# A change to a kernel

A Trainium2 kernel in raw Bass. Each change is traced through the code before it is run; then its result is given, and at the end why.

## The inputs

From the reference program:

~~~python
kernel_name = 'mk_gnn_ffn_d2_gnn_r8_821e35'
~~~

The reference program's inputs, by name, type and shape:

~~~text
x: float32 [6250, 256]
src: int32 [106250]
dst: int32 [106250]
edge_attr_64: float32 [106250, 64]
L0_gnn_W: float32 [256, 256]
L0_gnn_att_src: float32 [4, 64]
L0_gnn_att_dst: float32 [4, 64]
L0_gnn_bias: float32 [256]
L0_ffn_router_w1: float32 [256, 128]
L0_ffn_router_b1: float32 [128]
L0_ffn_router_w2: float32 [128, 6]
L0_ffn_router_b2: float32 [6]
L0_ffn_expert_w1: float32 [6, 256, 256]
L0_ffn_expert_b1: float32 [6, 256]
L0_ffn_expert_w2: float32 [6, 256, 256]
L0_ffn_expert_b2: float32 [6, 256]
L0_ffn_expert_w3: float32 [6, 256, 256]
L0_ffn_expert_b3: float32 [6, 256]
L1_gnn_W1: float32 [256, 320]
L1_gnn_W2: float32 [256, 256]
L1_gnn_att_l: float32 [1, 256]
L1_gnn_att_r: float32 [1, 256]
L1_gnn_bias: float32 [256]
L1_ffn_Wr: float32 [256, 8]
L1_ffn_br: float32 [8]
L1_ffn_W1: float32 [8, 256, 256]
L1_ffn_b1: float32 [8, 256]
L1_ffn_g1: float32 [8, 256]
L1_ffn_be1: float32 [8, 256]
L1_ffn_m1: float32 [8, 256]
L1_ffn_v1: float32 [8, 256]
L1_ffn_W2: float32 [8, 256, 256]
L1_ffn_b2: float32 [8, 256]
L1_ffn_g2: float32 [8, 256]
L1_ffn_be2: float32 [8, 256]
L1_ffn_m2: float32 [8, 256]
L1_ffn_v2: float32 [8, 256]
L1_ffn_Wo: float32 [8, 256, 256]
L1_ffn_bo: float32 [8, 256]
~~~

## The kernel

This version passes the check below. Parts that the changes do not touch are left out, as marked.

~~~python
from contextlib import ExitStack
import numpy as np
import concourse.bass as bass
from concourse import mybir
F32 = mybir.dt.float32
I32 = mybir.dt.int32
BF16 = mybir.dt.bfloat16
ALU = mybir.AluOpType
ACT = mybir.ActivationFunctionType
AX = mybir.AxisListType
P = 128
N = 6250
D = 256
TN = 125
NT = N // TN
E = 106250
EP = 125
EC = E // EP
C = 4
# ... lines 20 to 22 left out
Q = 2 * C
LOG_UE = 9
EPAD = E + UE
AE = 64
RING = 4
# ... lines 28 to 30 left out
GN = GT * TN
NG = NT // GT
BIG = 1.0e30
# ... lines 34 to 36 left out
HEADS = (4, 1)
SLOPES = (0.2, 0.01)
EXPERTS = (6, 8)
def build(nc, a, out):
    ctx = ExitStack()
    with ctx:
        def sb(name, shape, dt=F32, scope=ctx):
            return scope.enter_context(nc.sbuf_tensor(name, shape, dt))
        sems = {}
        stage = [0]
        def S(name):
            if name not in sems:
                sems[name] = nc.alloc_semaphore(name=f"{name}_{stage[0]}")
            return sems[name]
# ... lines 51 to 55 left out
        def after(eng, name, count):
            if not isinstance(count, int) or count > 0:
                eng.wait_ge(S(name), count)
        def held(eng, name):
            eng.sem_inc(S(name), 1)
        def copy(out_, in_):
            return nc.vector.tensor_scalar(out_, in_, 1.0, None, ALU.mult)
        bank = [ctx.enter_context(nc.psum_tensor(f"bank{k}", [P, 512], F32)) for k in range(8)]
# ... lines 64 to 69 left out
        X = sb("X", [TN, NT, D])
        ident = sb("ident", [P, P])
        iota_n = sb("iota_n", [P, TN])
        nid = sb("nid", [P, NT])
        base = sb("base", [P, NT])
        ones = sb("ones", [P, P])
# ... lines 76 to 87 left out
        mrun = [sb(f"mrun{l}", [TN, NT * HEADS[l]]) for l in (0, 1)]
        ue_bc = sb("ue_bc", [EP, AE])
        with ExitStack() as sc:
# ... lines 91 to 135 left out
            with nc.Block() as block:
# ... lines 137 to 198 left out
                def _(pe):
# ... lines 200 to 203 left out
                    for o in range(2):
                        mm = nc.tensor.matmul(bank[1][0:EP, 0:AE], attl_b[:, o, :], w1a[:, o, :], start=(o == 0), stop=(o == 1))
                    mm.then_inc(S("ue_mm"), 1)
                @block.vector
                def _(v):
# ... lines 209 to 230 left out
                    with v.Fori(0, NT) as t:
                        v.wait_ge(S("bound"), t + 1)
                        nc.vector.tensor_scalar(below[:, :], dstf[:, :], bound[0:EP, bass.ds(t, 1)], 0.0, ALU.is_lt, ALU.add,
                                                accum_out=cnt[:, bass.ds(t + 1, 1)]).then_inc(S("bound"), 1)
                    v.wait_ge(S("bound"), NT + 1)
                    v.sem_inc(S("counts"), 1)
                    v.wait_ge(S("ptr_mm"), 1)
                    k = [0]
                    def step(ins):
                        k[0] += 1
                        ins.then_inc(S("unit_step"), 1)
# ... lines 242 to 266 left out
                    def edge_scores(kk, slot, n):
                        v.wait_ge(S(f"ea_in{slot}"), n)
                        v.wait_ge(S("q_step"), kk * 2) if not isinstance(kk, int) else None
                        nc.vector.tensor_tensor(qp[:, :, :], ea_t[:, slot, :, :], ue_bc[:, :].unsqueeze(1).broadcast_to([EP, EB, AE]),
                                                ALU.mult).then_inc(S("ea_used"), 1)
                        v.wait_ge(S("ea_used"), kk + 1)
                        nc.vector.tensor_reduce(q_t[:, bass.ds(kk * EB, EB)], qp[:, :, :], AX.X, ALU.add).then_inc(S("q_step"), 2)
# ... lines 274 to 278 left out
                    v.sem_inc(S("q_made"), 1)
        def sqrt_stats():
            with nc.Block() as block:
                @block.scalar
                def _(act):
                    nc.scalar.activation(std[:, :], mv[:, :, 1], ACT.Sqrt, bias=eps_ln[0:TN, :]).then_inc(S("std"), 1)
# ... lines 285 to 289 left out
        def x_stats():
            with nc.Block() as block:
                @block.vector
                def _(v):
                    with v.Fori(0, NT // 2) as h:
                        for r in range(2):
                            nc.vector.bn_stats(stats[:, r, :], X[:, bass.ds(h * 2 + r, 1), :].rearrange("p o d -> p (o d)")).then_inc(S("stat"), 1)
# ... lines 297 to 305 left out
        def node_rows(l, acc, sc):
            H = HEADS[l]
            DH = D // H
            W = DH + 1
            NW = H * W + H
# ... lines 311 to 322 left out
            with nc.Block() as block:
                @block.sync
                def _(sp):
                    if l == 0:
                        sp.dma_start(wraw[:, :, 0:D], a["L0_gnn_W"].rearrange("(k p) n -> p k n", p=P)).then_inc(S(p + "w"), 16)
                        for s, name in enumerate(("L0_gnn_att_src", "L0_gnn_att_dst")):
                            sp.dma_start(att[:, s, :], a[name].rearrange("(o h) d -> o (h d)", o=1).broadcast_to([P, D])).then_inc(S(p + "w"), 16)
# ... lines 330 to 334 left out
                    def store(t, r, n):
                        after(sp, p + "T", n)
                        held(sp, p + "T_seen")
                        sp.dma_start(rows_d[l][bass.ds(t * TN, TN), :], T[:, r, 0:H * W]).then_inc(S(p + f"row_out{r}"), 16)
# ... lines 339 to 344 left out
                def _(pe):
                    if l == 1:
                        pe.wait_ge(S(p + "w"), 64)
                        for o in range(2):
                            for k in range(2):
                                mm = nc.tensor.transpose(bank[k][:, o * P:(o + 1) * P], w2raw[:, o, k * P:(k + 1) * P], ident[:, :])
                        for k in range(2):
                            for o in range(2):
                                mm = nc.tensor.matmul(bank[2 + k][:, 0:1], wraw[:, o, k * P:(k + 1) * P], attc[:, o, :],
                                                      start=(o == 0), stop=(o == 1))
                        mm.then_inc(S(p + "w2T"), 1)
                    pe.wait_ge(S(p + "wext"), 1)
                    with pe.Fori(0, NT // 2) as h:
                        for r in range(2):
                            t1 = h * 2 + (r + 1)
                            pe.wait_ge(S(p + "xn"), t1)
                            for k in range(2):
                                mm = nc.tensor.transpose(bank[4 + r][:, k * P:k * P + TN], xn[:, r, k * P:(k + 1) * P], ident[0:TN, 0:TN])
                            mm.then_inc(S(p + "xT"), 1)
                            pe.wait_ge(S(p + "xnT"), t1)
                            for k in range(2):
                                mm = nc.tensor.matmul(bank[6 + r][0:TN, 0:NW], xnT[:, r, k, :], wext[:, k, :], start=(k == 0), stop=(k == 1))
                            mm.then_inc(S(p + "row_mm"), 1)
                @block.scalar
                def _(act):
                    act.wait_ge(S(p + "xT"), 1)
                    with act.Fori(0, NT // 2) as h:
                        for r in range(2):
                            t1 = h * 2 + (r + 1)
                            act.wait_ge(S(p + "xT"), t1)
                            nc.scalar.copy(xnT[:, r, :, :], bank[4 + r][:, 0:2 * P].rearrange("p (k n) -> p k n", k=2)[:, :, 0:TN]).then_inc(S(p + "xnT"), 1)
                @block.vector
                def _(v):
                    if l == 0:
# ... lines 379 to 381 left out
                        for s in range(2):
                            nc.vector.tensor_tensor(prod[:, s, :, :], wraw[:, :, 0:D], att[:, s, :].unsqueeze(1).broadcast_to([P, 2, D]), ALU.mult).then_inc(S(p + "prod"), 1)
                        v.wait_ge(S(p + "prod"), 2)
                        pv = prod[:, :, :, :].rearrange("p s k (h d) -> p s k h d", h=H)
                        for k in range(2):
                            nc.vector.tensor_reduce(wext[:, k, 0:H * W].rearrange("p (h w) -> p h w", h=H)[:, :, DH], pv[:, 0, k, :, :], AX.X, ALU.add)
                            ins = nc.vector.tensor_reduce(wext[:, k, H * W:NW], pv[:, 1, k, :, :], AX.X, ALU.add)
                        ins.then_inc(S(p + "wext"), 1)
                    else:
                        v.wait_ge(S(p + "w2T"), 1)
                        for k in range(2):
                            nc.vector.tensor_copy(wext[:, k, 0:D], bank[k][:, 0:D])
                            nc.vector.tensor_copy(wext[:, k, D:D + 1], bank[2 + k][:, 0:1])
                        nc.vector.tensor_copy(wext[:, :, D + 1:D + 2], attr[:, :, :]).then_inc(S(p + "wext"), 1)
                        nc.vector.memset(acc[:, :], 0.0)
                        nc.vector.memset(mrun[l][:, :], -BIG)
                    for r in range(2):
                        v.sem_inc(S(p + f"row_out{r}"), 16)
                    with v.Fori(0, NT // 2) as h:
                        for r in range(2):
                            t = h * 2 + r
                            nc.vector.tensor_scalar(xn[:, r, :], X[:, bass.ds(t, 1), :].rearrange("p o d -> p (o d)"), mv[:, bass.ds(t, 1), 0:1].rearrange("p o d -> p (o d)"), rstd[:, bass.ds(t, 1)],
                                                    ALU.subtract, ALU.mult).then_inc(S(p + "xn"), 1)
                            v.wait_ge(S(p + "row_mm"), t + 1)
                            v.wait_ge(S(p + f"row_out{r}"), h * 16 + 16)
                            nc.vector.tensor_copy(T[:, r, :], bank[6 + r][0:TN, 0:NW]).then_inc(S(p + "T"), 1)
                            v.wait_ge(S(p + "T"), t + 1)
                            copy(ad[l][:, bass.ds(t * H, H)], T[:, r, H * W:NW])
                            if l == 0:
                                copy(acc[:, bass.ds(t * H * W, H * W)], T[:, r, 0:H * W])
                                nc.vector.tensor_tensor(z[:, bass.ds(t * H, H)], T[:, r, 0:H * W].rearrange("p (h w) -> p h w", h=H)[:, :, DH],
                                                        T[:, r, H * W:NW], ALU.add)
                    if l == 0:
                        nc.vector.memset(stats[:, 0, :], 0.0).then_inc(S(p + "z"), 1)
                        v.wait_ge(S(p + "z"), 1)
                        nc.vector.scalar_tensor_tensor(mrun[l][:, :], z[:, :], SLOPES[l], z[:, :], ALU.mult, ALU.max)
                        nc.vector.memset(acc[:, :].rearrange("p (t w) -> p t w", w=W)[:, :, DH:W], 1.0)
        def attention(l, acc, sc):
            H = HEADS[l]
            DH = D // H
            W = DH + 1
# ... lines 423 to 434 stand in the diff
            NEQ = sb(p + "NEQ", [Q * H, P + 1], F32, sc)
# ... lines 436 to 448 stand in the diff
            le = sb(p + "le", [P, Q, H], F32, sc)
            te = sb(p + "te", [P, Q, H], F32, sc)
            tm = sb(p + "tm", [P, 2, Q, H], F32, sc)
            wt = sb(p + "wt", [P, 2, Q, H], F32, sc)
# ... lines 453 to 461 stand in the diff
                with eng.Fori(0, BODIES - 2) as it:
                    for r in range(RING):
                        slot(it * RING + (RING + r), r)
                for i in range(SU + LAG - RING, SU + LAG):
                    slot(i, i % RING)
            def has(i, lag):
                return not isinstance(i, int) or lag <= i < SU + lag
            def late(i, k):
                return not isinstance(i, int) or i >= k
            def filled(i, r, n):
                if isinstance(i, int):
                    return (i // RING + 1) * n
                return (i - r) * (n // RING) + n
            def filled2(i, r, n):
                if isinstance(i, int):
                    return (i // 2 + 1) * n
                return (i - r % 2) * (n // 2) + n
            with nc.Block() as block:
                @block.sync
                def _(sp):
                    def slot(i, r):
                        if not has(i, 0):
                            return
                        if late(i, RING):
                            after(sp, p + f"rows_in{r}", filled(i - RING, r, 16 * Q))
                            held(sp, p + "rows_seen")
                            after(sp, p + "dloc", i - (RING - 1))
                            held(sp, p + "dloc_seen")
                        if late(i, 2):
# ... lines 491 to 495 left out
                        for u in range(2):
                            s = sp.value_load(unit_i[0:1, bass.ds(i * 4 + 2 * u, 1)], min_val=0, max_val=E)
                            sp.dma_start(pack[:, r, u * C:(u + 1) * C, :],
                                         pack_d[bass.ds(s, UE), :].rearrange("(p c) k -> p c k", p=P)).then_inc(S(p + f"pack_in{r}"), 16)
                            sp.dma_start(drow[:, r % 2, u, :], dst_d[:, bass.ds(s, UE)]).then_inc(S(p + f"drow_in{r % 2}"), 16)
                            if l == 1:
                                sp.dma_start(qe[:, r, u * C:(u + 1) * C],
                                             q_d[bass.ds(s, UE)].rearrange("(p c) -> p c", p=P)).then_inc(S(p + f"q_in{r}"), 16)
                    run(sp, slot)
                @block.gpsimd
                def _(pool):
                    def slot(i, r):
                        if not has(i, 0):
                            return
                        pool.wait_ge(S(p + f"pack_in{r}"), filled(i, r, 32))
                        if late(i, RING):
                            after(pool, p + "summed", i * 2 - 2 * (RING - 1))
                        held(pool, p + "pool_seen")
                        for q in range(Q):
                            nc.gpsimd.indirect_dma_start(G[:, r, q, :], None, rows_d[l],
                                                         bass.IndirectOffsetOnAxis(ap=pack[:, r, q, 0:1], axis=0)).then_inc(S(p + f"rows_in{r}"), 16)
                    run(pool, slot)
                @block.tensor
                def _(pe):
                    def slot(i, r):
                        r1, r2 = (r - 1) % RING, (r - 2) % RING
                        if has(i, 0):
                            pe.wait_ge(S(p + f"drow_in{r % 2}"), filled2(i, r, 32))
                            if late(i, 1):
                                after(pe, p + "mt_abs", i)
                            for u in range(2):
                                mm = nc.tensor.matmul(bank[2 + u][0:TN, :], ones_bf[:, :], drow[:, r % 2, u, :], start=True, stop=True)
                            mm.then_inc(S(p + "spread"), 1)
                        if has(i, 1):
                            pe.wait_ge(S(p + "SEL"), i)
                            held(pe, p + "sel_seen")
                            nc.tensor.transpose(selT_ps[:, 0:QH], SEL[:, :], ident[0:QH, 0:QH])
                            nc.tensor.transpose(selT_ps[:, QH:2 * QH], NEQ[:, 1:P + 1], ident[0:QH, 0:QH]).then_inc(S(p + "selT"), 1)
                            pe.wait_ge(S(p + "RS"), i)
# ... lines 535 to 550 stand in the diff
                        if has(i, 0):
                            pe.wait_ge(S(p + "b"), i + 1)
                            if late(i, 1):
                                after(pe, p + "RUN", i)
# ... lines 555 to 570 stand in the diff
                    def slot(i, r):
                        r1, r2 = (r - 1) % RING, (r - 2) % RING
                        if has(i, 1):
# ... lines 574 to 580 stand in the diff
                            nc.scalar.activation(to, tm[:, r % 2, :, :], ACT.Exp).then_inc(S(p + "w"), 1)
                        if has(i, 0):
                            act.wait_ge(S(p + "spread"), i + 1)
# ... lines 584 to 590 stand in the diff
                            act.wait_ge(S(p + "delta"), i)
                            if late(i, RING):
                                after(act, p + "merged", i - (RING - 1))
# ... lines 594 to 611 stand in the diff
                        r1, r2, r3 = (r - 1) % RING, (r - 2) % RING, (r - 3) % RING
                        cur, one, two, three = (has(i, k) for k in range(4))
                        jm = [tile_of(i - 3, u) for u in range(2)] if three else None
                        jn = [tile_of(i - 1, u) for u in range(2)] if one else None
                        def merge(u):
                            if not three:
                                return
                            if u == 0:
                                v.wait_ge(S(p + "summed"), i * 2 - 4)
                                v.wait_ge(S(p + "c1"), i - 2)
                            if u == 1 or late(i, 4):
                                after(v, p + "acc", (i - 3) * 2 + u)
                            for h in range(H):
                                at = acc[:, bass.ds(jm[u] * HW + h * W, W)]
                                ins = nc.vector.scalar_tensor_tensor(at, at, c1[:, r3, u, h:h + 1], bank[4 + u][0:TN, h * W:(h + 1) * W],
                                                                     ALU.mult, ALU.add)
                            ins.then_inc(S(p + "acc"), 1)
                        def scale(k):
                            if not two:
# ... lines 631 to 655 stand in the diff
                                after(v, p + "selT", i - 1)
                            nc.vector.tensor_tensor(NEQ[:, 1:P], LT[:, 1:P], LT[:, 0:P - 1], ALU.not_equal).then_inc(S(p + "NEQ"), 1)
                        if cur:
                            v.wait_ge(S(p + f"pack_in{r}"), filled(i, r, 32))
                            if late(i, 2):
                                after(v, p + "rowT", i - 1)
                            for u in range(2):
                                ins = nc.vector.tensor_scalar(dloc[:, r % 2, u * C:(u + 1) * C, :],
                                                              pack[:, r, u * C:(u + 1) * C, 1:2].bitcast(F32).broadcast_to([P, C, H]),
                                                              ubase[:, bass.ds(i * 2 + u, 1)], None, ALU.subtract)
                            ins.then_inc(S(p + "dloc"), 1)
# ... lines 667 to 722 stand in the diff
                            if l == 0:
                                nc.vector.tensor_copy(b[:, r % 2, :, :], src_part).then_inc(S(p + "b"), 1)
                            else:
# ... lines 726 to 750 stand in the diff
            DH = D // H
            W = DH + 1
            HW = H * W
            p = f"f{l}_"
            bias = sb(p + "bias", [TN, D], F32, sc)
            den = sb(p + "den", [TN, NT * H], F32, sc)
            y = sb(p + "y", [TN, 2, D], F32, sc)
            with nc.Block() as block:
                @block.sync
                def _(sp):
                    sp.dma_start(bias[:, :], a[f"L{l}_gnn_bias"].rearrange("(o d) -> o d", o=1).broadcast_to([TN, D])).then_inc(S(p + "bias"), 16)
                @block.vector
                def _(v):
                    nc.vector.tensor_scalar(den[:, :], acc[:, :].rearrange("p (t w) -> p t w", w=W)[:, :, DH], 1e-30, None, ALU.max).then_inc(S(p + "den"), 1)
                    v.wait_ge(S(p + "den"), 1)
                    nc.vector.reciprocal(den[:, :], den[:, :]).then_inc(S(p + "den"), 1)
                    v.wait_ge(S(p + "den"), 2)
                    v.wait_ge(S(p + "bias"), 16)
                    with v.Fori(0, NT // 2) as h:
                        for r in range(2):
                            t = h * 2 + r
                            nc.vector.tensor_tensor(y[:, r, :].rearrange("p (h w) -> p h w", h=H),
                                                    acc[:, bass.ds(t * HW, HW)].rearrange("p (h w) -> p h w", h=H)[:, :, 0:DH],
                                                    den[:, bass.ds(t * H, H)].unsqueeze(2).broadcast_to([TN, H, DH]), ALU.mult)
                            nc.vector.tensor_tensor(X[:, bass.ds(t, 1), :].rearrange("p o d -> p (o d)"), X[:, bass.ds(t, 1), :].rearrange("p o d -> p (o d)"),
                                                    bias[:, :], ALU.add).then_inc(S(p + "y"), 1)
                        for r in range(2):
                            t = h * 2 + r
                            xt = X[:, bass.ds(t, 1), :].rearrange("p o d -> p (o d)")
                            v.wait_ge(S(p + "y"), h * 2 + 2)
                            nc.vector.tensor_tensor(xt, xt, y[:, r, :], ALU.add).then_inc(S(p + "x"), 1)
                        for r in range(2):
# ... lines 783 to 785 left out
                            nc.vector.bn_stats(stats[:, r, :], X[:, bass.ds(t, 1), :].rearrange("p o d -> p (o d)")).then_inc(S(p + "s"), 1)
# ... lines 787 to 793 left out
        def experts(l, sc):
            NX = EXPERTS[l]
# ... lines 796 to 804 left out
            NQ = (2, 10)[l]
# ... lines 806 to 811 left out
            before = sb(p + "before", [TN, NX, NX], F32, sc)
# ... lines 813 to 844 left out
            with nc.Block() as block:
                @block.sync
                def _(sp):
# ... lines 848 to 853 left out
                    else:
                        sp.dma_start(bo[:, :], a["L1_ffn_bo"]).then_inc(S(p + "w"), 16)
                        def flush(i, r):
                            if isexp(i):
                                sp.wait_ge(S(p + "group"), i)
                                held(sp, p + "group_seen")
                                sp.dma_start(out_v[:, bass.ds((i - 1) * GT, GT), :], X[:, bass.ds((i - 1) * GT, GT), :]).then_inc(S("out_done"), 16)
# ... lines 861 to 869 left out
                def _(pe):
                    pe.wait_ge(S(p + "w"), 16 * 7)
                    pe.wait_ge(S(p + "sw"), 16 * (NQ + (4, 2)[l]))
                    for k in range(2):
                        mm = nc.tensor.transpose(bank[0][:, k * P:k * P + NQ * NX], tab_r[:, k * P:(k + 1) * P], ident[0:NQ * NX, 0:NQ * NX])
                    mm.then_inc(S(p + "tab_mm"), 1)
                    pe.wait_ge(S(p + "small"), 1)
                    def slot(i, r):
                        g = 1 - r
                        def prep(k):
                            if not isprep(i):
                                return
                            if k == 0:
# ... lines 883 to 885 left out
                                for u in range(GT):
                                    for kk in range(2):
                                        mm = nc.tensor.transpose(bank[6][:, kk * 256 + u * TN:kk * 256 + (u + 1) * TN], xn[:, u, kk * P:(kk + 1) * P],
                                                                 ident[0:TN, 0:TN])
                                mm.then_inc(S(p + "xT"), 1)
                            if k == 1:
                                pe.wait_ge(S(p + "xnT"), i + 1)
                                if l == 0:
                                    for kk in range(2):
                                        mm = nc.tensor.matmul(bank[7][:, 0:GN], wr[:, kk, :], xnT[:, r, kk, :], start=(kk == 0), stop=(kk == 1))
                                    mm.then_inc(S(p + "rh_mm"), 1)
                            if k == 2:
                                if l == 0:
                                    pe.wait_ge(S(p + "rhT"), i + 1)
                                    for u in range(GT):
                                        mm = nc.tensor.matmul(bank[7][0:TN, 256 + u * 16:256 + u * 16 + NX], rhT[:, u * TN:(u + 1) * TN], wr2[:, :],
                                                              start=True, stop=True)
                                else:
                                    for u in range(GT):
                                        for kk in range(2):
                                            mm = nc.tensor.matmul(bank[7][0:TN, 256 + u * 16:256 + u * 16 + NX], xnT[:, r, kk, u * TN:(u + 1) * TN],
                                                                  wr[:, kk, :], start=(kk == 0), stop=(kk == 1))
                                mm.then_inc(S(p + "lg_mm"), 1)
                            if k == 4:
                                pe.wait_ge(S(p + "cw"), i + 1)
                                for u in range(GT):
                                    mm = nc.tensor.transpose(bank[7][0:NX, u * P:u * P + TN], cw[:, r, u, :], ident[0:TN, 0:TN])
                                mm.then_inc(S(p + "cwT_mm"), 1)
                            if k == 5:
                                pe.wait_ge(S(p + "cwT"), i + 1)
                                for u in range(GT):
                                    mm = nc.tensor.matmul(bank[6][0:TN, u * 256:u * 256 + D], cwT[:, u, :], bo[:, :], start=True, stop=True)
                                mm.then_inc(S(p + "b3_mm"), 1)
                        def layer1(e):
# ... lines 920 to 923 left out
                            for m in range(2):
                                for kk in range(2):
                                    mm = nc.tensor.matmul(bank[m][:, 0:GN], w1[:, kk, e, m * P:(m + 1) * P], xnT[:, g, kk, :], start=(kk == 0), stop=(kk == 1))
                            mm.then_inc(S(p + "h1_mm"), 1)
                        def layer2(e):
# ... lines 929 to 933 left out
                            for m in range(2):
                                for kk in range(2):
                                    mm = nc.tensor.matmul(bank[2 + m][:, 0:GN], w2[:, kk, e, m * P:(m + 1) * P], h1[:, kk, :], start=(kk == 0), stop=(kk == 1))
                            mm.then_inc(S(p + "h2_mm"), 1)
                        def layer3(e):
# ... lines 939 to 943 left out
                            for u in range(GT):
                                for kk in range(2):
                                    mm = nc.tensor.matmul(bank[4 + u][0:TN, 0:D], h2[:, e % 2, kk, u * TN:(u + 1) * TN], w3[:, kk, e, :],
# ... lines 947 to 960 left out
                def _(act):
# ... lines 962 to 978 left out
                    if l == 1:
                        for q in range(2):
                            ins = nc.scalar.activation(sc_c[:, q, :, :], tab[:, :, 5 * q + 4, :], ACT.Sqrt, bias=eps_bn[:, :])
                        ins.then_inc(S(p + "bn_std"), 1)
                    act.wait_ge(S(p + "small"), 1)
                    def slot(i, r):
# ... lines 985 to 1002 left out
                        def relu(e, q):
# ... lines 1004 to 1011 left out
                            for m in range(2):
                                if l == 0:
                                    ins = nc.scalar.activation(dst[:, m, :], bank[2 * q + m][:, 0:GN], ACT.Relu, bias=tab[:, m, q, e:e + 1])
                                else:
                                    ins = nc.scalar.activation(dst[:, m, :], bank[2 * q + m][:, 0:GN], ACT.Relu, bias=bi_c[:, q, m, e:e + 1],
                                                               scale=sc_c[:, q, m, e:e + 1])
# ... lines 1018 to 1156 left out
~~~

## The check

Each version is built for the chip and then run in the instruction-level simulator with its race detector on. The run must end, and the outputs must be finite and agree with the reference within bounds. A version can fail by a data race, a semaphore race, a deadlock, NaN or inf, wrong values, a read of memory that it has not written, or a refusal by the build. The simulator fills memory that was never written with NaN and refuses most reads of bytes that still belong to an earlier tile. The race detector takes semaphore waits and drains, with what follows from them, as order. Queue order serves between TensorE's matmuls and transposes, except in the row-tile case below; on another engine it does not order a compute instruction's write after an earlier compute instruction's read, whatever the distance. It also counts as data races, when nothing orders them, two engines on one PSUM bank and 32-partition quadrant, reads included; two matmuls from different row tiles of one tiling mode into one bank and quadrant; and two Pool instructions in which different Q7 cores both read or both write the same 16 partitions, the cores being counted from each operand's start partition. A wait on an engine's compute instruction covers its earlier compute instructions. Most reads of SBUF or PSUM bytes last written under another tensor's name are refused, padding included.

## Change 1, to the kernel above

~~~diff
--- before.py
+++ after.py
@@ -423,12 +423,16 @@
             HW = H * W
             slope = SLOPES[l]
             p = f"g{l}_"
+            XE_LAST = 1
             pack = sb(p + "pack", [P, RING, Q, 2], I32, sc)
             drow = sb(p + "drow", [2, 2, 2, UE], BF16, sc)
             qe = sb(p + "qe", [P, RING, Q], F32, sc)
             G = sb(p + "G", [P, RING, Q, HW], F32, sc)
-            M = sb(p + "M", [P, RING, Q, TN], F32, sc)
-            MT = sb(p + "MT", [TN, 2, 2, C, P], F32, sc)
+            MR = 4 if l == 0 else 2
+            M = sb(p + "M", [P, MR, Q, TN], F32, sc)
+            MB = sb(p + "MB", [P, RING, Q, TN], BF16, sc)
+            MT = sb(p + "MT", [TN, 2, 2, C, P], BF16, sc)
+            mt_d = sb(p + "mt_d", [TN, 2, C, P], F32, sc)
             dloc = sb(p + "dloc", [P, 2, Q, H], F32, sc)
             b = sb(p + "b", [P, 2, Q, H], F32, sc)
             LT = sb(p + "LT", [Q * H, P], F32, sc)
@@ -436,13 +440,22 @@
             FB = sb(p + "FB", [Q * H, P], F32, sc)
             RUN = sb(p + "RUN", [Q * H, P], F32, sc)
             SEL = sb(p + "SEL", [Q * H, P], F32, sc)
-            RS = sb(p + "RS", [P, 2, Q, H], F32, sc)
+            RS = sb(p + "RS", [P, 4, Q, H], BF16, sc)
+            RS_r = sb(p + "RS_r", [P, Q, H], F32, sc)
+            sm = sb(p + "sm", [TN, Q, H], F32, sc)
+            adb = sb(p + "adb", [TN, NT, 3, H], BF16, sc)
+            adr = sb(p + "adr", [TN, NT, H], F32, sc)
+            rhs = sb(p + "rhs", [TN, 2, 2, 3, H], BF16, sc)
+            old = sb(p + "old", [TN, 2, H], F32, sc)
+            mnew = sb(p + "mnew", [TN, 2, H], F32, sc)
+            mres = sb(p + "mres", [TN, 2, H], F32, sc)
+            XS = sb(p + "XS", [P, Q, 2, H], F32, sc)
             gone = sb(p + "gone", [TN, Q, H], F32, sc)
             top = sb(p + "top", [TN, Q, H], F32, sc)
             amax = sb(p + "amax", [TN, 2, H], F32, sc)
             zn = sb(p + "zn", [TN, 2, H], F32, sc)
             mloc = sb(p + "mloc", [TN, 2, H], F32, sc)
-            rhs2 = sb(p + "rhs2", [TN, 2, 2, H], F32, sc)
+            adn = sb(p + "adn", [TN, 2, H], F32, sc)
             delta = sb(p + "delta", [TN, 2, H], F32, sc)
             c1 = sb(p + "c1", [TN, RING, 2, H], F32, sc)
             ze = sb(p + "ze", [P, Q, H], F32, sc)
@@ -453,9 +466,9 @@
             QH = Q * H
             adl, mr = ad[l], mrun[l]
             rowT_ps = bank[0][0:QH, 0:2 * P]
-            V_ps = bank[6][0:TN, 0:2 * QH]
+            V_ps = bank[6][0:TN, 0:4 * QH]
             selT_ps = bank[1][:, 0:2 * QH]
-            Xe_ps = bank[7][:, 0:2 * QH]
+            Xe_ps = bank[7][:, 0:6 * QH]
             def run(eng, slot):
                 for i in range(RING):
                     slot(i, i)
@@ -535,16 +548,18 @@
                             if late(i, 2):
                                 after(pe, p + "top", i - 1)
                             for q in range(Q):
-                                mm = nc.tensor.matmul(V_ps[:, q * 2 * H:(q + 1) * 2 * H], M[:, r1, q, :], RS[:, :, q, :], start=True, stop=True)
+                                mm = nc.tensor.matmul(V_ps[:, q * 4 * H:(q + 1) * 4 * H], MB[:, r1, q, :], RS[:, :, q, :], start=True, stop=True)
                             mm.then_inc(S(p + "V"), 1)
                         def sums(u):
                             if not has(i, 2):
                                 return
                             pe.wait_ge(S(p + "scaled"), i * 2 - (3 - u))
+                            if l == 0:
+                                pe.wait_ge(S(p + "M"), i - 1)
                             if late(i, 3):
                                 after(pe, p + "acc", i * 2 - (5 - u))
                             for q in range(u * C, (u + 1) * C):
-                                mm = nc.tensor.matmul(bank[4 + u][0:TN, 0:HW], M[:, r2, q, :], G[:, r2, q, :],
+                                mm = nc.tensor.matmul(bank[4 + u][0:TN, 0:HW], M[:, r2 % MR, q, :], G[:, r2, q, :],
                                                       start=(q % C == 0), stop=(q % C == C - 1))
                             mm.then_inc(S(p + "summed"), 1)
                         sums(0)
@@ -555,16 +570,19 @@
                             held(pe, p + "b_seen")
                             nc.tensor.transpose(rowT_ps[:, 0:P], b[:, r % 2, :, :].rearrange("p q h -> p (q h)"), ident[:, :])
                             nc.tensor.transpose(rowT_ps[:, P:2 * P], dloc[:, r % 2, :, :].rearrange("p q h -> p (q h)"), ident[:, :]).then_inc(S(p + "rowT"), 1)
+                        if XE_LAST:
+                            sums(1)
                         if has(i, 1):
-                            pe.wait_ge(S(p + "rhs2"), i)
+                            pe.wait_ge(S(p + "rhs"), i)
                             pe.wait_ge(S(p + "MT"), i)
                             if late(i, 2):
-                                after(pe, p + "te", i - 1)
+                                after(pe, p + "XS", i - 1)
                             for q in range(Q):
-                                mm = nc.tensor.matmul(Xe_ps[:, q * 2 * H:(q + 1) * 2 * H], MT[:, r1 % 2, q // C, q % C, :],
-                                                      rhs2[:, q // C, :, :], start=True, stop=True)
+                                mm = nc.tensor.matmul(Xe_ps[:, q * 6 * H:(q + 1) * 6 * H], MT[:, r1 % 2, q // C, q % C, :],
+                                                      rhs[:, q // C, :, :, :], start=True, stop=True)
                             mm.then_inc(S(p + "Xe"), 1)
-                        sums(1)
+                        if XE_LAST == 0:
+                            sums(1)
                     run(pe, slot)
                 @block.scalar
                 def _(act):
@@ -574,7 +592,7 @@
                             act.wait_ge(S(p + "selT"), i)
                             if late(i, 2):
                                 after(act, p + "V", i - 1)
-                            nc.scalar.copy(RS[:, :, :, :].rearrange("p k q h -> p (k q h)"), selT_ps).then_inc(S(p + "RS"), 1)
+                            nc.scalar.copy(RS[:, 0:4:3, :, :].rearrange("p k q h -> p k (q h)"), selT_ps.rearrange("p (k n) -> p k n", k=2)).then_inc(S(p + "RS_hi"), 1)
                         if has(i, 2):
                             act.wait_ge(S(p + "tm"), i - 1)
                             to = wt[:, r % 2, :, :] if l == 1 else G[:, r2, :, :].rearrange("p q (h w) -> p q h w", h=H)[:, :, :, DH]
@@ -584,7 +602,7 @@
                             if late(i, 2):
                                 after(act, p + "Xe", i - 1)
                             for u in range(2):
-                                ins = nc.scalar.activation(MT[:, r % 2, u, :, :], bank[2 + u][0:TN, :].rearrange("p (e c) -> p c e", c=C), ACT.Abs,
+                                ins = nc.scalar.activation(mt_d[:, u, :, :], bank[2 + u][0:TN, :].rearrange("p (e c) -> p c e", c=C), ACT.Abs,
                                                            bias=unode[0:TN, bass.ds(i * 2 + u, 1)])
                             ins.then_inc(S(p + "mt_abs"), 1)
                         if has(i, 1):
@@ -594,18 +612,31 @@
                             nc.scalar.activation(c1[:, r1, :, :], delta[:, :, :], ACT.Exp).then_inc(S(p + "c1"), 1)
                         if has(i, 0):
                             act.wait_ge(S(p + "mt_abs"), i + 1)
-                            nc.scalar.activation(MT[:, r % 2, :, :, :], MT[:, r % 2, :, :, :], ACT.Relu, bias=ones[0:TN, 0:1], scale=-1.0).then_inc(S(p + "MT"), 1)
+                            nc.scalar.activation(MT[:, r % 2, :, :, :], mt_d[:, :, :, :], ACT.Relu, bias=ones[0:TN, 0:1], scale=-1.0).then_inc(S(p + "MT"), 1)
                             act.wait_ge(S(p + "rowT"), i + 1)
                             if late(i, 1):
                                 after(act, p + "NEQ", i)
                             nc.scalar.copy(LT[:, :], rowT_ps[:, P:2 * P]).then_inc(S(p + "LT"), 1)
+                        if has(i, 0) and l == 0:
+                            act.wait_ge(S(p + "MB"), i + 1)
+                            if late(i, RING):
+                                after(act, p + "summed", (i - 3) * 2)
+                            nc.scalar.copy(M[:, r, :, :], MB[:, r, :, :]).then_inc(S(p + "M"), 1)
                     run(act, slot)
                 @block.vector
                 def _(v):
                     nc.vector.memset(NEQ[:, :], 1.0).then_inc(S(p + "NEQ_set"), 1)
                     v.wait_ge(S(p + "NEQ_set"), 1)
-                    V = V_ps.rearrange("p (q k h) -> p q k h", k=2, h=H)
-                    XE = Xe_ps.rearrange("p (q k h) -> p q k h", k=2, h=H)
+                    V = V_ps.rearrange("p (q s h) -> p q s h", s=4, h=H)
+                    adv = adl[:, :].rearrange("p (t h) -> p t h", h=H)
+                    nc.vector.tensor_copy(adb[:, :, 0, :], adv).then_inc(S(p + "ad1"), 1)
+                    v.wait_ge(S(p + "ad1"), 1)
+                    nc.vector.tensor_tensor(adr[:, :, :], adv, adb[:, :, 0, :], ALU.subtract).then_inc(S(p + "ad1"), 1)
+                    v.wait_ge(S(p + "ad1"), 2)
+                    nc.vector.tensor_copy(adb[:, :, 1, :], adr[:, :, :]).then_inc(S(p + "ad1"), 1)
+                    v.wait_ge(S(p + "ad1"), 3)
+                    nc.vector.tensor_tensor(adb[:, :, 2, :], adr[:, :, :], adb[:, :, 1, :], ALU.subtract).then_inc(S(p + "ad1"), 1)
+                    v.wait_ge(S(p + "ad1"), 4)
                     def tile_of(i, u):
                         return v.value_load(unit_i[0:1, bass.ds(i * 4 + (2 * u + 1), 1)], min_val=0, max_val=NT - 1)
                     def slot(i, r):
@@ -631,25 +662,31 @@
                                 return
                             if k == 0:
                                 v.wait_ge(S(p + "w"), i - 1)
+                                if l == 1:
+                                    nc.vector.memset(G[:, r2, :, DH:W], 1.0)
                             if l == 0:
-                                g = G[:, r2, 2 * k:2 * k + 2, :].rearrange("p q (h w) -> p (q h) w", h=H)
-                                ins = nc.vector.tensor_tensor(g[:, :, 0:DH], g[:, :, 0:DH], g[:, :, DH:W].broadcast_to([P, 2 * H, DH]), ALU.mult)
-                            else:
-                                if k == 0:
-                                    nc.vector.memset(G[:, r2, :, DH:W], 1.0)
-                                m = M[:, r2, 2 * k:2 * k + 2, :]
-                                ins = nc.vector.tensor_tensor(m, m, wt[:, r % 2, 2 * k:2 * k + 2, :].broadcast_to([P, 2, TN]), ALU.mult)
-                            if k % 2 == 1:
+                                g = G[:, r2, k, :].rearrange("p (h w) -> p h w", h=H)
+                                ins = nc.vector.tensor_tensor(g[:, :, 0:DH], g[:, :, 0:DH], g[:, :, DH:W].broadcast_to([P, H, DH]), ALU.mult)
+                            elif k % 2 == 1:
+                                ins = nc.vector.tensor_tensor(M[:, r2 % MR, k - 1:k + 1, :], MB[:, r2, k - 1:k + 1, :],
+                                                              wt[:, r % 2, k - 1:k + 1, :].broadcast_to([P, 2, TN]), ALU.mult)
+                            if k % C == C - 1:
                                 ins.then_inc(S(p + "scaled"), 1)
                         def incidence(k):
                             if not cur:
                                 return
                             if k == 0:
                                 v.wait_ge(S(p + "dloc"), i + 1)
-                            ins = nc.vector.tensor_tensor(M[:, r, 2 * k:2 * k + 2, :], iota_n[:, :].unsqueeze(1).broadcast_to([P, 2, TN]),
+                            ins = nc.vector.tensor_tensor(MB[:, r, 2 * k:2 * k + 2, :], iota_n[:, :].unsqueeze(1).broadcast_to([P, 2, TN]),
                                                           dloc[:, r % 2, 2 * k:2 * k + 2, 0:1].broadcast_to([P, 2, TN]), ALU.is_equal)
                             if k == 3:
-                                ins.then_inc(S(p + "M"), 1)
+                                ins.then_inc(S(p + "MB"), 1)
+                        n1 = [0]
+                        def chain(ins):
+                            n1[0] += 1
+                            ins.then_inc(S(p + f"c{n1[0]}"), 1)
+                        def linked():
+                            v.wait_ge(S(p + f"c{n1[0]}"), i)
                         if one:
                             v.wait_ge(S(p + "LT"), i)
                             if late(i, 2):
@@ -667,56 +704,93 @@
                         if one:
                             v.wait_ge(S(p + "NEQ"), i)
                             nc.vector.tensor_scalar(FB[:, :], NEQ[:, 0:P], -BIG, None, ALU.mult).then_inc(S(p + "FB"), 1)
-                        incidence(0)
-                        if one:
+                            if late(i, 2):
+                                after(v, p + "Xe", i - 1)
+                            for u in range(2):
+                                copy(rhs[:, u, 0, :, :].rearrange("p s h -> p (s h)"), adb[:, bass.ds(jn[u], 1), :, :].rearrange("p o s h -> p (o s h)"))
                             v.wait_ge(S(p + "FB"), i)
                             nc.vector.tensor_tensor_scan(RUN[:, :], FB[:, :], rowT_ps[:, 0:P], 0.0, ALU.add, ALU.max).then_inc(S(p + "RUN"), 1)
                         if two:
                             v.wait_ge(S(p + "Xe"), i - 1)
-                            nc.vector.tensor_tensor(ze[:, :, :], b[:, r % 2, :, :], XE[:, :, 0, :], ALU.add).then_inc(S(p + "ze"), 1)
+                            nc.vector.tensor_reduce(XS[:, :, :, :].rearrange("p q k h -> p (q k) h"), Xe_ps.rearrange("p (n s h) -> p n h s", s=3, h=H),
+                                                    AX.X, ALU.add).then_inc(S(p + "XS"), 1)
                         if one:
                             v.wait_ge(S(p + "RUN"), i)
                             nc.vector.tensor_tensor(SEL[:, :], RUN[:, :], NEQ[:, 1:P + 1], ALU.mult).then_inc(S(p + "SEL"), 1)
+                            for u in range(2):
+                                copy(adn[:, u, :], adl[:, bass.ds(jn[u] * H, H)])
+                        if two:
+                            v.wait_ge(S(p + "XS"), i - 1)
+                            nc.vector.tensor_tensor(ze[:, :, :], b[:, r % 2, :, :], XS[:, :, 0, :], ALU.add).then_inc(S(p + "ze"), 1)
+                        merge(0)
                         if two:
                             v.wait_ge(S(p + "ze"), i - 1)
                             nc.vector.scalar_tensor_tensor(le[:, :, :], ze[:, :, :], slope, ze[:, :, :], ALU.mult, ALU.max).then_inc(S(p + "le"), 1)
                         if one:
-                            for u in range(2):
-                                copy(rhs2[:, u, 0, :], adl[:, bass.ds(jn[u] * H, H)])
+                            v.wait_ge(S(p + "RS_hi"), i)
+                            nc.vector.tensor_tensor(RS_r[:, :, :].rearrange("p q h -> p (q h)"), selT_ps[:, 0:QH], RS[:, 0, :, :].rearrange("p q h -> p (q h)"),
+                                                    ALU.subtract).then_inc(S(p + "RS_r"), 1)
                         if two:
                             v.wait_ge(S(p + "le"), i - 1)
-                            nc.vector.tensor_tensor(te[:, :, :], le[:, :, :], XE[:, :, 1, :], ALU.subtract).then_inc(S(p + "te"), 1)
-                        incidence(1)
+                            nc.vector.tensor_tensor(te[:, :, :], le[:, :, :], XS[:, :, 1, :], ALU.subtract).then_inc(S(p + "te"), 1)
+                        if one:
+                            v.wait_ge(S(p + "RS_r"), i)
+                            nc.vector.tensor_copy(RS[:, 1, :, :], RS_r[:, :, :]).then_inc(S(p + "RS_mid"), 1)
                         if two:
                             v.wait_ge(S(p + "te"), i - 1)
                             if late(i, 4):
                                 after(v, p + "w", i - 3)
                             nc.vector.tensor_scalar(tm[:, r % 2, :, :], te[:, :, :], 0.0, None, ALU.min).then_inc(S(p + "tm"), 1)
-                        merge(0)
-                        incidence(2)
+                        if one:
+                            v.wait_ge(S(p + "RS_mid"), i)
+                            nc.vector.tensor_tensor(RS[:, 2, :, :], RS_r[:, :, :], RS[:, 1, :, :], ALU.subtract).then_inc(S(p + "RS"), 1)
                         merge(1)
                         if one:
+                            if late(i, 2):
+                                after(v, p + "c1", i - 1)
+                            m_at = [mr[:, bass.ds(jn[u] * H, H)] for u in range(2)]
+                            if late(i, 2):
+                                after(v, p + "kept1", i - 1)
+                            copy(old[:, 0, :], m_at[0]).then_inc(S(p + "old0"), 1)
                             v.wait_ge(S(p + "V"), i)
-                            nc.vector.tensor_scalar(gone[:, :, :], V[:, :, 1, :], -1.0, BIG, ALU.add, ALU.mult).then_inc(S(p + "gone"), 1)
+                            nc.vector.tensor_reduce(sm[:, :, :], V[:, :, 0:3, :].rearrange("p q s h -> p q h s"), AX.X, ALU.add)
+                            chain(nc.vector.tensor_scalar(gone[:, :, :], V[:, :, 3, :], -1.0, BIG, ALU.add, ALU.mult))
                         scale(0)
                         if one:
-                            v.wait_ge(S(p + "gone"), i)
-                            nc.vector.tensor_tensor(top[:, :, :], gone[:, :, :], V[:, :, 0, :], ALU.add).then_inc(S(p + "top"), 1)
+                            linked()
+                            nc.vector.tensor_tensor(top[:, :, :], gone[:, :, :], sm[:, :, :], ALU.add).then_inc(S(p + "top"), 1)
                         scale(1)
                         if one:
                             v.wait_ge(S(p + "top"), i)
-                            nc.vector.tensor_reduce(amax[:, :, :], top[:, :, :].rearrange("p (u c) h -> p u h c", u=2), AX.X, ALU.max).then_inc(S(p + "amax"), 1)
+                            chain(nc.vector.tensor_reduce(amax[:, :, :], top[:, :, :].rearrange("p (u c) h -> p u h c", u=2), AX.X, ALU.max))
                         scale(2)
                         if one:
-                            v.wait_ge(S(p + "amax"), i)
-                            nc.vector.tensor_tensor(zn[:, :, :], amax[:, :, :], rhs2[:, :, 0, :], ALU.add).then_inc(S(p + "zn"), 1)
+                            linked()
+                            chain(nc.vector.tensor_tensor(zn[:, :, :], amax[:, :, :], adn[:, :, :], ALU.add))
                         scale(3)
+                        if one:
+                            linked()
+                            chain(nc.vector.scalar_tensor_tensor(mloc[:, :, :], zn[:, :, :], slope, zn[:, :, :], ALU.mult, ALU.max))
+                        scale(4)
+                        if one:
+                            linked()
+                            v.wait_ge(S(p + "old0"), i)
+                            chain(nc.vector.tensor_tensor(mnew[:, 0, :], mloc[:, 0, :], old[:, 0, :], ALU.max))
+                        scale(5)
+                        if one:
+                            linked()
+                            chain(copy(m_at[0], mnew[:, 0, :]))
+                        scale(6)
+                        if one:
+                            linked()
+                            chain(copy(old[:, 1, :], m_at[1]))
+                        scale(7)
+                        if one:
+                            linked()
+                            chain(nc.vector.tensor_tensor(mnew[:, 1, :], mloc[:, 1, :], old[:, 1, :], ALU.max))
                         if three:
                             v.wait_ge(S(p + "acc"), (i - 3) * 2 + 2)
                             v.sem_inc(S(p + "merged"), 1)
-                        if one:
-                            v.wait_ge(S(p + "zn"), i)
-                            nc.vector.scalar_tensor_tensor(mloc[:, :, :], zn[:, :, :], slope, zn[:, :, :], ALU.mult, ALU.max).then_inc(S(p + "mloc"), 1)
                         if cur:
                             v.wait_ge(S(p + f"rows_in{r}"), filled(i, r, 16 * Q))
                             src_part = G[:, r, :, :].rearrange("p q (h w) -> p q h w", h=H)[:, :, :, DH]
@@ -726,25 +800,23 @@
                                 v.wait_ge(S(p + f"q_in{r}"), filled(i, r, 32))
                                 nc.vector.tensor_tensor(b[:, r % 2, :, :], src_part, qe[:, r, :].unsqueeze(2), ALU.add).then_inc(S(p + "b"), 1)
                         if one:
-                            v.wait_ge(S(p + "mloc"), i)
-                            if late(i, 2):
-                                after(v, p + "c1", i - 1)
-                            for u in range(2):
-                                m_at = mr[:, bass.ds(jn[u] * H, H)]
-                                if u == 1 or late(i, 2):
-                                    after(v, p + "mrun", (i - 1) * 2 + u)
-                                nc.vector.tensor_tensor(rhs2[:, u, 1, :], mloc[:, u, :], m_at, ALU.max).then_inc(S(p + "mnew"), 1)
-                                if u == 0:
-                                    incidence(3)
-                                v.wait_ge(S(p + "mnew"), (i - 1) * 2 + (u + 1))
-                                nc.vector.tensor_tensor(delta[:, u, :], m_at, rhs2[:, u, 1, :], ALU.subtract).then_inc(S(p + "delta_u"), 1)
-                                v.wait_ge(S(p + "delta_u"), (i - 1) * 2 + (u + 1))
-                                copy(m_at, rhs2[:, u, 1, :]).then_inc(S(p + "mrun"), 1)
-                            v.wait_ge(S(p + "mrun"), (i - 1) * 2 + 2)
-                            v.sem_inc(S(p + "rhs2"), 1)
-                            v.sem_inc(S(p + "delta"), 1)
-                        else:
-                            incidence(3)
+                            linked()
+                            copy(m_at[1], mnew[:, 1, :]).then_inc(S(p + "kept1"), 1)
+                            nc.vector.tensor_copy(rhs[:, :, 1, 0, :], mnew[:, :, :]).then_inc(S(p + "m_hi"), 1)
+                            nc.vector.tensor_tensor(delta[:, :, :], old[:, :, :], mnew[:, :, :], ALU.subtract).then_inc(S(p + "delta"), 1)
+                        incidence(0)
+                        if one:
+                            v.wait_ge(S(p + "m_hi"), i)
+                            nc.vector.tensor_tensor(mres[:, :, :], mnew[:, :, :], rhs[:, :, 1, 0, :], ALU.subtract).then_inc(S(p + "mres"), 1)
+                        incidence(1)
+                        if one:
+                            v.wait_ge(S(p + "mres"), i)
+                            nc.vector.tensor_copy(rhs[:, :, 1, 1, :], mres[:, :, :]).then_inc(S(p + "m_mid"), 1)
+                        incidence(2)
+                        if one:
+                            v.wait_ge(S(p + "m_mid"), i)
+                            nc.vector.tensor_tensor(rhs[:, :, 1, 2, :], mres[:, :, :], rhs[:, :, 1, 1, :], ALU.subtract).then_inc(S(p + "rhs"), 1)
+                        incidence(3)
                     run(v, slot)
         def finish_attention(l, acc, sc):
             H = HEADS[l]
~~~

### Trace

**Step 1. Hunks in order.**
- Allocations: M becomes `[P, MR, Q, TN]` with MR 4 (l=0) or 2 (l=1). New names are bf16 MB, fp32 mt_d, RS_r, sm, adb, adr, rhs, old, mnew, mres, XS and adn. MT and RS become bf16.
- PSUM views: V_ps has 4·QH = 128 columns of bank 6 at l=0, Xe_ps 6·QH = 192 of bank 7.
- PE: V reads MB, sums read `M[:, r2 % MR]` and wait on "M" at l=0, Xe reads rhs and follows `sums(1)`.
- Scalar: "RS_hi" copy, mt_abs into mt_d, and a copy of MB into M at l=0.
- Vector: adb prologue, eight-step scale, `chain`/`linked` over semaphores `c{n}`, XS reduce, three-part RS and rhs, incidence into MB.

**Step 2. Legality of the new operands.** V takes `MB[:, r1, q, :]` and `RS[:, :, q, :]`, both bf16, fp32 out. Xe takes MT and rhs, both bf16. Each output fits one 2 KiB bank. `RS[:, 0:4:3]` picks planes 0 and 3; vector writes 1 and 2, so all four are written before V. `sm` and `XS` reduce one PSUM operand into fp32. RS_r has one PSUM and one SBUF input. No illegal operand shows. SBUF growth at l=0 is mainly MB at 8000 bytes and adb plus adr at 2000; the total depends on left-out lines.

**Step 3. Is mt_d overwritten while MT is still being made?** Slot i writes mt_d with one buffer; slot i-1's Relu reads it on the same engine, where issue order is not enough. Slot i opens with `act.wait_ge(S(p + "selT"), i)`. PE gave selT after `SEL >= i`, and vector gave SEL after `v.wait_ge(S(p + "LT"), i)`. LT number i follows the Relu of slot i-1 on scalar, so the wait covers it. Slot 1 already has this wait; slot 0 has no predecessor.

**Step 4. M and MB reuse.** At l=0 scalar overwrites M[r] after `summed >= (i-3)*2`, which is tile i-4 complete. For i=4 that is 2, tile 0. PE reads tile i-2 after `M >= i-1`. At l=1, scale in slot 4 writes M[0] for tile 2; tile 0's sums gave summed 2, while merge(0) waited for 4. MB[r] at slot i was last copied by scalar in slot i-4; `w >= i-1`, given by scalar in slot i, covers that copy. Closed.

**Step 5. RS, V and rhs reuse.** Scalar waits `V >= i-1` before RS planes 0 and 3. Vector writes planes 1 and 2 after `RS_hi >= i`, which follows that wait. PE reads after `RS >= i`, and bank 1's vector read precedes that increment. rhs is rewritten after `Xe >= i-1`, which is tile i-2. PE overwrites bank 7 after `XS >= i-1`, the last read of it.

**Step 6. Can slots deadlock?** In slot i vector gives SEL; PE gives selT; scalar gives RS_hi; vector gives RS; PE gives V. tm leads to w, w to scale, then b and delta, then rhs and MB. Scalar's last item, the M copy, waits on `MB >= i+1`, which vector gives at the end of slot i with nothing needed from scalar after its w. PE's Xe waits for rhs i and MT i, the latter from scalar slot i-1. No cycle appears.

**Step 7. What are the chain semaphores called?** `chain` does `n1[0] += 1` then `ins.then_inc(S(p + f"c{n1[0]}"), 1)`. Every slot starts with `n1 = [0]`, so the first chained instruction, `gone`, increments `S(p + "c1")`. Scalar still has `nc.scalar.activation(c1[:, r1, :, :], delta[:, :, :], ACT.Exp).then_inc(S(p + "c1"), 1)`. `S` is keyed by name alone and p is `g{l}_` in both, so both increment one semaphore. The other seven names, c2 to c8, meet no printed user.

**Step 8. Run "c1" by hand at l=0.**
- Slot 1: `gone` makes it 1. `linked()` waits for 1. Scalar's Exp cannot have counted yet, since it waits `delta >= 1`, later in vector's slot. Top is ordered. Then Exp makes it 2.
- Slot 2: scale(0) waits `w >= 1`. That w comes from scalar's slot 2, after slot 1's Exp on the same queue, so c1 is already 2 there. `gone` is issued just before scale(0), and `linked()` after scale(0) waits `c1 >= 2`. It passes whether or not slot 2's `gone` has finished.
- Slot 3: c1 has reached at least 4 while `linked()` asks for 3. A middle slot i has at least 2(i-1) against i, and the last likewise.

**Step 9. Does another line order gone before top in slot 2?** The instructions after `gone` are the scale(0) multiply, waiting only on w, and then `tensor_tensor(top, gone, sm, ALU.add)`. Here w depends on tm, issued earlier than `gone`. The V wait precedes `gone`. So nothing waits on `gone` or on the `sm` reduce before it. The Trainium skill states that the DRAIN does not make a Vector read after a Vector write safe and is not a visibility fence. Thus top reads gone and sm unordered.

**Step 10. Is it a semaphore race instead?** The increments alternate: gone1, Exp1, gone2, Exp2. Exp1 follows delta 1, after gone1. gone2 follows V 2, which follows RS_hi from scalar slot 2, after Exp1. So the increments are ordered; the slot-2 wait is met by Exp1 already, a definite but wrong increment. Merge's `c1 >= i-2` is weakened too, yet w of the preceding slot covers that Exp. The unordered bytes are those of gone and sm.

**Step 11. Weighing.** The other new handshakes traced above close. The name collision disables the first `linked()` from slot 2 of layer 0, on every schedule. The forecast is a data race on gone and sm, with a semaphore-race report the nearest alternative.

Verdict before the run: it fails with a data race (chance of passing: 4 in 100).

### Result

The version failed with a data race.

~~~text
RaceCondition: Single-core race (core 0)
READ(g0_gone) without proper synchronization with prior op WRITE(g0_gone) which is DVE instruction #612, but this READ is only synchronized with DVE instructions through #609.
Prior Instruction I-2253 : DVE TensorScalarPtr out=[dt.float32@g0_gone_set:[[32, 125], [1, 32]]] in=[dt.float32@bank6_set+12:[[512, 125], [16, 8], [1, 4]], -1, 1000000000000000000000000000000] op0=AluOpType.add reverse0=False op1=AluOpType.mult reverse1=False apply_transpose=False is_tensor_scalar_addr=False is_scalar_tensor_tensor=False is_tensor_tensor_scan=False negate_second_output=False  update:S[g0_c1_3]++1
Current Instruction I-2257 : DVE TensorTensor wait:S[g0_c1_3]>=2 out=[dt.float32@g0_top_set:[[32, 125], [1, 32]]] in=[dt.float32@g0_gone_set:[[32, 125], [1, 32]], dt.float32@g0_sm_set:[[32, 125], [1, 32]]] op=AluOpType.add  update:S[g0_top_3]++1
~~~

## Trying a fix

Steps 7 to 9 found this: `top` (I-2257) reads g0_gone on `g0_c1_3>=2`, which the Exp's increment already meets, so DVE #612 (I-2253) stays uncovered beyond #609. The chain needs semaphores of its own; renaming both helper lines also restores merge's count of "c1".

~~~diff
--- before.py
+++ after.py
@@ -685,7 +685,7 @@
                         def chain(ins):
                             n1[0] += 1
-                            ins.then_inc(S(p + f"c{n1[0]}"), 1)
+                            ins.then_inc(S(p + f"link{n1[0]}"), 1)
                         def linked():
-                            v.wait_ge(S(p + f"c{n1[0]}"), i)
+                            v.wait_ge(S(p + f"link{n1[0]}"), i)
                         if one:
                             v.wait_ge(S(p + "LT"), i)
~~~

Each of link1 to link8 gains one per slot from the vector engine, so `linked()` asks for exactly the current slot's count, and the wait on `gone` covers the `sm` reduce. "c1" counts only Exps again, as merge and the delta reuse expect. One extra semaphore per layer is needed. The other handshakes close on the printed lines; a hidden fault in accuracy or the semaphore total remains the main risk. Chance of passing: 88 in 100.

The patched version passed the check.

The run confirms that counters of their own order `gone` before `top`; the patched version was not run on a chip. It shows neither the chain's other seven names nor the count for merge to have been faulty. The patch cures the fault: `linked()` now waits for the current slot's write. It costs one more semaphore per layer and gives up nothing of the change.

## Why change 1 failed

By the check, a Vector read of an earlier Vector write needs a wait or a drain that cannot pass before that write is done; here another engine's increment could meet the wait first. Before the change the step had a semaphore of its own. Chip harm is unclear: the Trainium skill says DRAIN does not make such a read safe, but one intervening Vector op removed the stale read as measured, and the `scale(0)` multiply stands between.

The trace in hindsight. One detail of step 1 is false: it lists `adb` and `rhs` among the fp32 names, while the diff allocates both as `BF16`, as step 2 says of rhs; the verdict does not rest on it. Steps 7 and 8 decided the case, and both hold. Recounts agree: eight chained names; 128 and 192 PSUM columns; MB 8000 bytes, adb plus adr 2000. The `sm` read that step 9 names beside `gone` was unordered too, though the message names `gone` alone; the patched version orders both. The result settles step 10: a data race was reported. The passing run also settles, for the simulator, the hazards that steps 3 to 6 closed, and the space total that step 2 left to unprinted lines.

To carry over. When a helper generates semaphore names, list every name it produces and search the whole kernel for other users under the same prefix, then count which increment can meet each wait.
